# A change to a kernel

A Trainium2 kernel in raw Bass. Each change is traced through the code before it is run; then its result is given, and at the end why.

## The inputs

From the reference program:

~~~python
kernel_name = 'mk_perceiver_d2_seqx_r4_6d7c9e'
~~~

The reference program's inputs, by name, type and shape:

~~~text
x: float32 [1, 128, 256]
ctx_1024: float32 [1, 12544, 256]
mask_BxSxS2_ff1: float32 [1, 128, 12544]
L0_xattn_Wq: float32 [256, 256]
L0_xattn_bq: float32 [256]
L0_xattn_Wk: float32 [256, 256]
L0_xattn_bk: float32 [256]
L0_xattn_Wv: float32 [256, 256]
L0_xattn_bv: float32 [256]
L0_attn_ln1_w: float32 [256]
L0_attn_ln1_b: float32 [256]
L0_attn_q_w: float32 [64, 256]
L0_attn_q_b: float32 [64]
L0_attn_k_w: float32 [64, 256]
L0_attn_k_b: float32 [64]
L0_attn_v_w: float32 [256, 256]
L0_attn_v_b: float32 [256]
L0_attn_o_w: float32 [256, 256]
L0_attn_o_b: float32 [256]
L0_attn_ln2_w: float32 [256]
L0_attn_ln2_b: float32 [256]
L0_attn_f1_w: float32 [1024, 256]
L0_attn_f1_b: float32 [1024]
L0_attn_f2_w: float32 [256, 1024]
L0_attn_f2_b: float32 [256]
L0_ffn_w_gate: float32 [1024, 256]
L0_ffn_w_up: float32 [1024, 256]
L0_ffn_w_down: float32 [256, 1024]
L1_xattn_Wq: float32 [256, 256]
L1_xattn_bq: float32 [256]
L1_xattn_Wk: float32 [256, 256]
L1_xattn_bk: float32 [256]
L1_xattn_Wv: float32 [256, 256]
L1_xattn_bv: float32 [256]
L1_xattn_Wo: float32 [256, 256]
L1_xattn_bo: float32 [256]
L1_attn_time_decay: float32 [256]
L1_attn_time_first: float32 [256]
L1_attn_time_mix: float32 [256]
L1_attn_combined_mix: float32 [256]
L1_attn_Wk: float32 [256, 256]
L1_attn_Wv: float32 [256, 256]
L1_attn_Wr: float32 [256, 256]
L1_attn_Wo: float32 [256, 256]
L1_ffn_w1: float32 [1024, 256]
L1_ffn_conv_w: float32 [1024, 1, 3]
L1_ffn_conv_b: float32 [1024]
L1_ffn_w2: float32 [256, 1024]
~~~

## The kernel

This version passes the check below. Parts that the changes do not touch are left out, as marked.

~~~python
from contextlib import ExitStack
import concourse.bass as bass
from concourse import mybir
ALU = mybir.AluOpType
ACT = mybir.ActivationFunctionType
F32 = mybir.dt.float32
BF16 = mybir.dt.bfloat16
AX_X = mybir.AxisListType.X
P = 128
D = 256
DC = D // P
H = 16
HD = D // H
# ... lines 14 to 17 left out
GT = 8
GK = GT * P
NG = -(-NB // GT)
HALF = GK // 2
VW = 32
FF = 1024
# ... lines 24 to 26 left out
ROUND = 12582912.0
MASK_SCALE = 1e-4
LN_EPS = 1e-5
BLOCKS = 2 * NG
SPLIT = 4
LONE_FROM = 2
def perceiver(nc, a, out):
    with ExitStack() as ctx:
        def sb(name, shape, dt=F32):
            return ctx.enter_context(nc.sbuf_tensor(name, shape, dt))
        signals = {}
        def sig(name):
            if name not in signals:
                signals[name] = ctx.enter_context(nc.semaphore(name))
            return signals[name]
        ps_scores = ctx.enter_context(nc.psum_tensor("ps_scores", [P, 4, 512], F32))
        ps_max = ctx.enter_context(nc.psum_tensor("ps_max", [P, 2, 512], F32))
        ps_proj = ctx.enter_context(nc.psum_tensor("ps_proj", [P, 512], F32))
        ps_out = ctx.enter_context(nc.psum_tensor("ps_out", [P, 512], F32))
# ... lines 46 to 49 left out
        k_full = [sb(f"k_full{b}", [P, DC, GK]) for b in range(3)]
        k_high = [sb(f"k_high{b}", [P, DC, GK], BF16) for b in range(2)]
        values = [sb(f"values{b}", [P, GT, H, VW]) for b in range(2)]
        probs = sb("probs", [P, 4, 8 * P])
        q_pad = sb("q_pad", [P, DC, 2 * P])
        q_high = sb("q_high", [P, DC, 2, P], BF16)
# ... lines 56 to 66 stand in the diff
        ident16 = sb("ident16", [P, P], BF16)
        causal = sb("causal", [P, P])
        ones = sb("ones", [P, P])
        minus16 = sb("minus16", [P, P], BF16)
        wq = [sb(f"wq{l}", [P, DC, D]) for l in range(2)]
        wk = [sb(f"wk{l}", [P, DC, D]) for l in range(2)]
        wv = [sb(f"wv{l}", [P, DC, D]) for l in range(2)]
# ... lines 74 to 88 left out
        def cut(r, sizes):
            at, got = 0, []
# ... lines 91 to 116 left out
        def w_stage(n):
            at = 2 * FF * n if n < 3 else 4 * DC * D + 2 * FF * (n - 3)
            return room_w[:, at:at + 2 * FF]
        PIECE = 512
        PIECES = 2 * FF // PIECE
# ... lines 122 to 134 stand in the diff
            return NB * (m // NG) + GT * (m % NG)
        def halves(m):
            return -(-size(m) // 4)
        def key_units(m):
            return DC * halves(m)
        def value_units(m):
            return -(-size(m) // 2)
# ... lines 142 to 155 left out
        def stage(m, t=0):
            return m + max(0, min(m - NG, 2)) + int(is_split(m) and t >= SPLIT)
        def in_stage(m, t):
            return t - SPLIT if is_split(m) and t >= SPLIT else t
# ... lines 160 to 162 left out
        def tiles_to(s):
            m, first = block_of(s)
            return tile0(m) + (SPLIT if first else size(m))
        def ends_stage(m, t):
            return t == size(m) - 1 or is_split(m) and t == SPLIT - 1
        STAGES_OF = ((0, NG), (NG, BLOCKS + 2))
        CHAINS = {(NG, SPLIT - 2): NG + 1, (NG, 5): NG + 2, (NG + 1, 0): NG + 3}
        def chained(m, t):
            if (m, t) in CHAINS:
                return CHAINS[m, t]
            if m == NG or m % NG + 1 == NG:
                return None
            return stage(m + 1) if t == (CHAIN_AT if size(m + 1) == GT else LONE_FROM) else None
        def rowed(m, t):
            return stage(m, SPLIT) if is_split(m) and t == SPLIT - 1 else stage(m + 1) if t == ROWS_AT and m % NG + 1 < NG else None
# ... lines 178 to 183 left out
        def scores_in(m, t, half):
            if lone(m, t) and t % 2 and half == 0:
                return ps_max[:, :, :]
            return ps_scores[:, 2 * half:2 * half + 2, :]
        def pair_bank(i):
            return (ps_scores[:, 0:2, :], ps_scores[:, 2:4, :], ps_max[:, :, :])[i % 3]
        def max_of(m, j):
            if halves(m) == 1:
# ... lines 192 to 202 stand in the diff
            l, n = divmod(m, NG)
            own, now, ahead = (0, 0, 0), (0, 0, 0), (0, 0, 0)
# ... lines 205 to 207 left out
            elif m == NG + 1:
# ... lines 209 to 212 left out
            elif n + 1 < NG and size(m + 1) < GT:
                now = ((2, 0, 2), (2, 0, 2), (2, 0, 0))[t] if t < 3 else now
            elif n + 1 < NG and t <= CHAIN_AT:
                now = (2, 0, 2 if t < CHAIN_AT else 0)
            if n + 2 < NG and m != NG:
                ahead = (0, 0, 2) if t == CHAIN_AT else (2, 0, 2) if t > CHAIN_AT else ahead
            return own, now, ahead
# ... lines 220 to 227 stand in the diff
                return "w_read", 1
            return None
        for l in range(2):
            done = {NG * l: (2 * H, H)[l]}
            read = {bank: maxima0(NG * l) + (2 * H, H)[l] for bank in range(2)}
# ... lines 233 to 238 left out
            for m in range(NG * l, NG * (l + 1)):
                for t in range(size(m)):
                    counts = count_at(m, t)
                    MAXIMA[m, t] = []
                    for k in range(3):
# ... lines 244 to 248 left out
                        for to, count in zip((m, m + 1, m + 2), counts):
                            at = done.get(to, 0)
# ... lines 251 to 274 left out
        def turn_bank(m, t):
            return ps_proj[:, :] if lone(m, t) else ps_max[:, TURN_BANK[m, t], :]
# ... lines 277 to 313 left out
        def _(sp):
            def need(name, value):
                if value > 0:
                    sp.wait_ge(sig(name), value)
            def row(dst, name, n, said):
                sp.dma_start(dst, a[name].rearrange("(o n) -> o n", o=1).to_broadcast([P, n])).then_inc(sig(said), 16)
            def col(dst, name):
                sp.dma_start(dst, a[name]).then_inc(sig("consts"), 16)
            def load_ctx(m):
                need("v_ready", values0(m - 2))
                need("k_ready", keys0(m - 2))
                first = GT * (m % NG)
                sp.dma_start(ctx_t[m % 3][:, 0:size(m), :, :], a["ctx_t"][:, first:first + size(m)]).then_inc(sig(f"ctx_loaded{m % 3}"), 16)
            def load_first_ctx(half):
                at = slice(4 * half, 4 * (half + 1))
                sp.dma_start(ctx_t[0][:, at, :, :], a["ctx_t"][:, at]).then_inc(sig(f"first_ctx{half}"), 16)
            def load_mask_n(m):
                need("max_free", maxima0(m - 1))
                first = GT * m
                sp.dma_start(three(mask_n[m % 2], GT)[:, 0:size(m), :], a["mask_n"][:, first:first + size(m)]).then_inc(sig(f"mask_n_loaded{m % 2}"), 16)
            def load_mask_t(m):
                need("scores_biased", tile0(m - 1))
                need("bias_added", 2 * tile0(m - 1))
                first = GT * m
                sp.dma_start(three(mask_t[m % 2], GT)[:, 0:size(m), :],
                             a["mask_t"][:, first:first + size(m)].rearrange("p t o q -> p (t o) q")).then_inc(sig(f"mask_t_loaded{m % 2}"), 16)
# ... lines 340 to 404 left out
        def _(pool):
            def need(name, value):
                if value > 0:
                    pool.wait_ge(sig(name), value)
            nc.gpsimd.memset(ident[:, :], 0.0).then_inc(sig("pool_fill"), 1)
            nc.gpsimd.memset(ident16[:, :], 0.0).then_inc(sig("pool_fill"), 1)
            nc.gpsimd.memset(causal[:, :], 1.0).then_inc(sig("pool_fill"), 1)
            pool.wait_ge(sig("pool_fill"), 3)
            for t in (ident, ident16):
                nc.gpsimd.affine_select(out=t[:, :], in_=t[:, :], compare_op=ALU.not_equal, fill=1.0, base=0,
# ... lines 415 to 422 stand in the diff
            pool.wait_ge(sig("values_filled"), 2)
            for b in range(2):
                nc.gpsimd.memset(values[b][:, :, :, HD:HD + 1], 1.0).then_inc(sig("values_filled"), 1)
            def bias(m, part):
# ... lines 427 to 429 left out
                nc.gpsimd.tensor_scalar(t, t, 1.0, 10000.0, ALU.subtract, ALU.mult).then_inc(sig("bias_t"), 1)
            def ternary(i):
                n, step, piece = i // (3 * PIECES), i // PIECES % 3, i % PIECES
                cols = slice(PIECE * piece, PIECE * (piece + 1))
# ... lines 434 to 438 left out
                if step == 0:
                    ins = nc.gpsimd.tensor_scalar(w, w, w_scale[:, n:n + 1], -1.0, ALU.mult, ALU.max)
                elif step == 1:
                    ins = nc.gpsimd.tensor_scalar(w, w, 1.0, ROUND, ALU.min, ALU.add)
                else:
                    ins = nc.gpsimd.tensor_scalar(tern[n][:, cols], w, ROUND, None, ALU.subtract)
                ins.then_inc(sig("tern_rounded"), 1)
            def high(m, c):
# ... lines 447 to 449 left out
                nc.gpsimd.tensor_copy(k_high[m % 2][:, c, keys], k_full[m % 3][:, c, keys]).then_inc(sig("k_high"), 1)
            def add_bias(m, t):
                T = tile0(m) + t
                for k in range(2):
                    pool.wait_ge(sig("scores_copied"), 2 * T + k + 1)
                    if k == 0 and t in (0, 4):
                        pool.wait_ge(sig("bias_t"), 2 * m + 1 + (t > 0))
# ... lines 457 to 471 stand in the diff
                nc.gpsimd.tensor_copy(k_high[0][:, 0, cols], k_full[0][:, 0, cols]).then_inc(sig("first_high"), 1)
            high(0, 1)
            for part in range(2):
                bias(0, part)
# ... lines 476 to 483 stand in the diff
                    if l == 0 and not lone(m, t):
# ... lines 485 to 500 stand in the diff
                            pool.wait_ge(sig("down_ready"), 1)
                        c, k = FC // 2 + m - TAPS_AT, t // 2
# ... lines 503 to 510 stand in the diff
                            if (k, c) == (NG, 0):
                                pool.wait_ge(sig("ln1_applied"), 1)
# ... lines 513 to 529 left out
        def _(act):
            def need(name, value):
                if value > 0:
                    act.wait_ge(sig(name), value)
# ... lines 534 to 556 left out
            def keys_out(m, j, bank=ps_proj):
# ... lines 558 to 562 left out
                nc.scalar.activation(k_full[m % 3][:, oc, half_cols(m, half)], bank[:, 0:width(m)], ACT.Identity,
                                     bias=bk[m // NG][:, oc:oc + 1]).then_inc(sig("k_copied"), 1)
            def values_out(m, u, bank=ps_proj):
                act.wait_ge(sig("v_ready"), values0(m) + u + 1)
                at = tiles_of(u)
                if m > 1:
# ... lines 569 to 586 stand in the diff
                need("pv_done", T - 1)
                for k in range(2):
                    nc.scalar.copy(prob(T, 1)[:, 512 * k:512 * (k + 1)], ps_scores[:, 2 + k, :]).then_inc(sig("scores_copied"), 1)
            def exp_in_place(m, t, half):
                T = tile0(m) + t
                if lone(m, t):
                    act.wait_ge(sig("last_biased"), 2 * lone_at(m, t) + 2 - half)
                else:
                    act.wait_ge(sig(("scores_biased", "bias_added")[half]), (T + 1, 2 * T + 2)[half])
                nc.scalar.activation(prob(T, half), prob(T, half), ACT.Exp).then_inc(sig(f"exp_done{half}"), 1)
            def exp_scores(m, t, half):
                T = tile0(m) + t
# ... lines 599 to 610 stand in the diff
                if keys_at(m, t):
                    keys_out(*keys_at(m, t))
# ... lines 613 to 618 left out
            for l in range(2):
# ... lines 620 to 642 left out
                            abs_sum(u - 7)
# ... lines 644 to 656 stand in the diff
                            projected(m, t)
                        elif l == 0:
# ... lines 659 to 665 stand in the diff
                            exp_in_place(m, t, 1)
                        else:
                            exp_scores(m, t, int(lone(m, t)))
# ... lines 669 to 676 stand in the diff
                    between_out(0)
# ... lines 678 to 682 left out
                    nc.scalar.activation(feat_e, feat_e, ACT.Exp).then_inc(sig("feat_exp"), 1)
# ... lines 684 to 720 left out
            nc.scalar.activation(kk, kk, ACT.Exp).then_inc(sig("k_exp"), 1)
            act.wait_ge(sig("krv_ready"), 2)
            nc.scalar.activation(num, ps_scores[:, 2, 0:D], ACT.Exp, scale=-1.0).then_inc(sig("r_exp"), 1)
            for first in (2 * D, 0):
                act.wait_ge(sig("exponents"), 1 + int(first == 0))
                nc.scalar.activation(ee[:, first:first + 2 * D], dd[:, first:first + 2 * D], ACT.Exp).then_inc(sig("exps"), 1)
# ... lines 727 to 749 left out
        def _(dve):
            links = [0]
            def link(ins):
                links[0] += 1
                ins.then_inc(sig("dve_link"), 1)
                dve.wait_ge(sig("dve_link"), links[0])
            def note(ins):
                links[0] += 1
                ins.then_inc(sig("dve_link"), 1)
            def out_(ins, name, value=1):
                ins.then_inc(sig(name), 1)
                dve.wait_ge(sig(name), value)
            def need(name, value):
                if value > 0:
                    dve.wait_ge(sig(name), value)
            v = nc.vector
            def ln(k, src, dst, then):
# ... lines 767 to 770 left out
                ins = v.tensor_scalar(dst, src, stat[:, 6:7], stat[:, 10:11], ALU.subtract, ALU.mult)
# ... lines 772 to 778 left out
            def ln_quant(k, src, dst, wn, at, name):
                link(v.bn_stats(stat[:, 0:6], src))
                ins = v.bn_aggr(stat[:, 6:8], stat[:, 0:6])
                ins.then_inc(sig("ln_var"), 1)
# ... lines 783 to 786 left out
                dve.wait_ge(sig("dve_link"), links[0])
# ... lines 788 to 793 left out
                for n, w in enumerate(wn):
                    v.tensor_scalar(stat[:, at + n:at + n + 1], stat[:, 33:34], w_inv[:, w:w + 1], None, ALU.mult).then_inc(sig("scales_made"), 1)
# ... lines 796 to 800 left out
            def quant_halves(src, dst, w, at, arrived, name):
# ... lines 802 to 804 left out
                dve.wait_ge(sig("dve_link"), links[0])
# ... lines 806 to 808 left out
                for half in range(2):
                    cols = slice(512 * half, 512 * (half + 1))
                    rounded(src(half), tmp_big(FF)[:, cols], dst[:, cols]).then_inc(sig(name), 1)
                note(v.tensor_scalar(stat[:, at:at + 1], stat[:, 13:14], 1.0 / 127.0, w_inv[:, w:w + 1], ALU.mult, ALU.mult))
                dve.wait_ge(sig("dve_link"), links[0])
            def tmp_big(width):
                return probs[:, 0, 0:width]
            def maximum(m, j):
# ... lines 817 to 821 left out
                if m < NG:
# ... lines 823 to 825 left out
                    ins = v.tensor_tensor_reduce(unread[:, j % 2, 0:width(m)], max_bank(m, j)[:, 0:width(m)], mask_n[m % 2][:, half_cols(m, half)],
                                                 1.0, -3e38, ALU.add, ALU.max, tile_max[:, h, half:half + 1])
                else:
                    ins = v.tensor_reduce(tile_max[:, h, half:half + 1], max_bank(m, j)[:, 0:width(m)], AX_X, ALU.max)
                ins.then_inc(sig("max_free"), 1)
# ... lines 831 to 837 left out
            def chain(m):
                c = sig("max_chain")
                of, first = block_of(m)
                one = first or halves(of) == 1
                dve.wait_ge(sig("max_free"), maxima0(of) + (H if one else 2 * H))
                ins = v.tensor_reduce(block_max[:, :], tile_max[:, :, 0:1] if one else tile_max[:, :, :], AX_X, ALU.max)
                if m < NG:
                    link(ins)
                    ins = v.scalar_tensor_tensor(out=block_max[:, :], in0=block_max[:, :], scalar=1 / MASK_SCALE,
# ... lines 847 to 857 stand in the diff
                out_(v.tensor_scalar(w_mean[:, cols], sums, 1.0 / (FF * D), 1e-5, ALU.mult, ALU.max), "w_read", 1 + cols.start // 3)
                link(v.reciprocal(w_scale[:, cols], w_mean[:, cols]))
                out_(v.tensor_copy(w_inv[:, cols], w_mean[:, cols]), "w_scaled", 1 + cols.start // 3)
# ... lines 861 to 864 left out
            def late_ternary(n):
                w = w_stage(n)
# ... lines 867 to 877 stand in the diff
                    dve.wait_ge(sig("bias_t"), 2 * m + 1 + (t > 0))
                dve.wait_ge(sig("scores_ready"), 2 * T + 1)
                need("pv_done", T - 1)
                v.tensor_tensor(prob(T, 0).rearrange("p (h q) -> p h q", h=8),
                                ps_scores[:, 0:2, :].rearrange("p a (h q) -> p (a h) q", q=P),
                                three(mask_t[m % 2], GT)[:, t, :].unsqueeze(1).to_broadcast([P, 8, P]),
# ... lines 884 to 890 left out
            def bias_last(m, t):
                T = tile0(m) + t
                dve.wait_ge(sig("bias_t"), 2 * m + 1 + (t >= 4))
                need("pv_done", T - 1)
                for half in (1, 0):
                    dve.wait_ge(sig("scores_ready"), 2 * T + 1 + half)
                    v.tensor_tensor(prob(T, half).rearrange("p (h q) -> p h q", h=8),
                                    scores_in(m, t, half).rearrange("p a (h q) -> p (a h) q", q=P),
# ... lines 899 to 905 stand in the diff
            dve.wait_ge(sig("x_loaded"), 16)
            hd = lambda t: t.rearrange("p (h d) -> p h d", h=H)
            for l in range(2):
# ... lines 909 to 916 left out
                for zz in range(2):
                    def of_half(x):
                        return x.rearrange("p (e z d) -> p e z d", z=2, d=HD)[:, :, zz, :]
                    if l == 0:
                        ins = v.tensor_scalar(qz5[:, zz, :, zz, :], of_half(qf), HD ** -0.5, None, ALU.mult)
                    else:
# ... lines 923 to 930 stand in the diff
                        maximum(0, j)
                else:
                    for i in range(H // 2):
# ... lines 934 to 938 left out
                for n in range(NG):
                    m = NG * l + n
                    for t in range(size(m)):
# ... lines 942 to 945 left out
                        if l == 0 and lone(m, t):
# ... lines 947 to 954 stand in the diff
                            dve.wait_ge(sig("consts"), 16 * 10)
                            dve.wait_ge(sig("vectors"), 16 * 5 * DC)
                            note(v.tensor_tensor(xs[0][:, :], xs[0][:, :], bv[:, :], ALU.add))
                            dve.wait_ge(sig("q_bias1"), 16)
                            v.tensor_scalar(bq[1][:, :], bq[1][:, :], HD ** -0.5, None, ALU.mult).then_inc(sig("q_bias_scaled"), 1)
# ... lines 960 to 965 left out
                        if (m, t) == (0, WEIGHTS_AT):
                            weight_scales(turn_bank(m, t)[:, 0:3], slice(0, 3), "w_sums")
                        for k, j in behind_weighing:
                            maximum(k, j)
                        if chained(m, t):
                            chain(chained(m, t))
                        if m + 2 < NG and t in (4, 5):
# ... lines 973 to 981 stand in the diff
                else:
                    link(ins)
                if l == 0:
# ... lines 985 to 1020 left out
                    def gated(half):
                        cols = slice(512 * half, 512 * (half + 1))
# ... lines 1023 to 1033 left out
            dve.wait_ge(sig("dve_link"), links[0])
# ... lines 1035 to 1047 left out
            for c in range(DC):
# ... lines 1049 to 1054 left out
                ins = v.scalar_tensor_tensor(out=xm3[:, c, :], in0=(before, after)[c], scalar=c_mix[:, c:c + 1], in1=xm3[:, c, :],
                                             op0=ALU.mult, op1=ALU.add)
                ins.then_inc(sig("xm_ready"), 1)
# ... lines 1058 to 1064 left out
            dve.wait_ge(sig("dve_link"), links[0])
# ... lines 1066 to 1068 left out
            v.tensor_tensor(d4[:, 3], kk3, pm3[:, :, 1:P + 1], ALU.subtract).then_inc(sig("exponents"), 1)
# ... lines 1070 to 1072 left out
            v.tensor_tensor(d4[:, 1], uk3, three(den), ALU.subtract).then_inc(sig("exponents"), 1)
# ... lines 1074 to 1082 left out
            dve.wait_ge(sig("dve_link"), links[0])
# ... lines 1084 to 1120 left out
        def _(pe):
            mm, tr = nc.tensor.matmul, nc.tensor.transpose
            def need(name, value):
                if value > 0:
                    pe.wait_ge(sig(name), value)
# ... lines 1126 to 1139 left out
            def values_whole(m, u, bank):
                l, at = m // NG, tiles_of(u)
# ... lines 1142 to 1158 left out
            def values_in(m, u, bank=ps_proj):
                l, at = m // NG, tiles_of(u)
# ... lines 1161 to 1185 left out
            def product(m, j, bank):
                c, half, zz, g = max_of(m, j)
                rows = slice(32 * g, 32 * (g + 1))
                mm(bank[:, 0:width(m)], q_high[rows, c, zz, :],
                   k_high[m % 2][rows, c, half_cols(m, half)], start=True, stop=True).then_inc(sig("max_ready"), 1)
            def maximum(m, j):
                J = maxima0(m) + j
                if m == 0 and j in (0, H // 2):
                    pe.wait_ge(sig("first_high"), 1 + j // (H // 2))
# ... lines 1195 to 1215 left out
            def scores(m, t):
                T = tile0(m) + t
                if in_stage(m, t) == 0:
                    pe.wait_ge(sig("max_copied"), stage(m, t) + 1)
# ... lines 1220 to 1225 left out
                elif m < NG:
                    need("scores_biased", T)
                    need("scores_copied", 2 * T)
# ... lines 1229 to 1244 stand in the diff
                if t == 0:
# ... lines 1246 to 1284 stand in the diff
                    return
                if lone(m, t):
# ... lines 1287 to 1304 stand in the diff
                    pe.wait_ge(sig(read_by[0][0]), read_by[0][1])
                read_by[0] = then
            def projections(m, t):
                if keys_at(m, t):
                    k, j = keys_at(m, t)
                    proj_free(("k_copied", keys0(k) + j + 1))
# ... lines 1311 to 1340 left out
            for l in range(2):
# ... lines 1342 to 1374 left out
                else:
                    for i in range(H // 2):
                        pair_maximum(NG, i)
                        if i in BESIDE_AT:
                            beside_in(BESIDE_AT.index(i))
                    beside_read(1)
# ... lines 1381 to 1387 stand in the diff
                    for j in range(FIRST_AHEAD):
                        maximum(1, j)
                    pe.wait_ge(sig("k_copied"), 7)
                for n in range(NG):
                    m = NG * l + n
                    for t in range(size(m)):
# ... lines 1394 to 1404 left out
                        if (m, t) == LATE_AT:
                            proj_free(("w_scaled", 2))
                            pe.wait_ge(sig("late_sums"), 2)
                            mm(ps_proj[:, 0:2], ones[:, :], w_sum[:, 3:5], start=True, stop=True).then_inc(sig("late_w_sums"), 1)
# ... lines 1409 to 1412 left out
                            maximum(k, j)
                if l == 0:
# ... lines 1415 to 1429 stand in the diff
                    turn_apart(xn).then_inc(sig("turned"), 1)
                    pe.wait_ge(sig("turned_copied"), 2)
# ... lines 1432 to 1439 left out
                    mm(ps_proj[:, 0:P], feat_t[0:FEAT, P:2 * P], feat_t[0:FEAT, 0:P], start=True, stop=True).then_inc(sig("att_ready"), 1)
                    pe.wait_ge(sig("att_masked"), 1)
                    pe.wait_ge(sig("v_one"), 1)
                    mm(ps_proj[:, 0:D + 1], att, vone[:, 0:D + 1], start=True, stop=True).then_inc(sig("num_ready"), 1)
# ... lines 1444 to 1480 left out
                    for half in range(2):
                        pe.wait_ge(sig("hq_made"), half + 1)
                        for c in range(4):
                            at = 512 * half + P * c
# ... lines 1485 to 1514 left out
            mm(ps_proj[:, 0:D], three(num)[:, 1, :], w_kvro[:, 3, 1, :], start=False, stop=True).then_inc(sig("rwkv_ready"), 1)
# ... lines 1516 to 1521 left out
            tr(ps_proj[:, 0:P], stat[:, 24:25].to_broadcast([P, P]), ident[:, :]).then_inc(sig("step_rows"), 1)
# ... lines 1523 to 1604 left out
~~~

## The check

Each version is built for the chip and then run in the instruction-level simulator with its race detector on. The run must end, and the outputs must be finite and agree with the reference within bounds. A version can fail by a data race, a semaphore race, a deadlock, NaN or inf, wrong values, a read of memory that it has not written, or a refusal by the build. The simulator fills memory that was never written with NaN and refuses most reads of bytes that still belong to an earlier tile.

## Change 1, to the kernel above

~~~diff
--- before.py
+++ after.py
@@ -56,11 +56,10 @@
         unread = sb("unread", [P, 2, HALF], BF16)
         tile_max = sb("tile_max", [P, H, 2])
         block_max = sb("block_max", [P, H])
-        max_wide = [sb(f"max_wide{b}", [P, 4, 4, 32], BF16) for b in range(2)]
+        max_of_head = [sb(f"max_of_head{b}", [P, H], BF16) for b in range(2)]
         max_rows = [sb(f"max_rows{b}", [P, 4 * P], BF16) for b in range(2)]
-        max_step = [sb(f"max_step{b}", [P, H]) for b in range(2)]
-        decay = [sb(f"decay{b}", [P, H]) for b in range(2)]
-        out_t = sb("out_t", [P, 512])
+        decay = sb("decay", [P, 4 * P])
+        out_t = decay
         acc = sb("acc", [P, H, HD + 1])
         rden = sb("rden", [P, H])
         ident = sb("ident", [P, P])
@@ -122,13 +121,11 @@
         TERN_AT = (1, 2, 5, 7)
         def prob(T, half):
             return probs[:, (2 * T + half) % 4, :]
-        HEADS = [[8 * c + 2 * g + z for c in range(2) for g in (2 * half, 2 * half + 1) for z in range(2)] for half in range(2)]
+        HEADS = [[8 * c + 2 * g + z for z in range(2) for c in range(2) for g in (2 * (half ^ c), 2 * (half ^ c) + 1)] for half in range(2)]
         def place(h):
             return 4 * (h % 8 // 2 % 2) + 2 * (h // 8) + h % 2
         def run_max(m):
-            return max_wide[m % 2][:, :, :, 0:1].rearrange("p (c z) g o -> p c g (z o)", c=DC)
-        def by_head(x):
-            return x[:, :].rearrange("p (c g z) -> p c g z", c=DC, z=2)
+            return max_of_head[m % 2][:, :]
         def size(m):
             return min(GT, NB - GT * (m % NG))
         def tile0(m):
@@ -192,11 +189,13 @@
                 return j // 8, 0, j // 4 % 2, j % 4
             c, half, zz, g = j // 16, j // 8 % 2, j // 4 % 2, j % 4
             return (half, c, zz, g) if is_split(m) else (c, half, zz, g)
-        def sums_turned_in(m, t):
-            return in_stage(m, t) == SUMS_AT and stage(m, t) > STAGES_OF[m // NG][0]
+        def decayed_in(m, t):
+            return in_stage(m, t) == 0 and stage(m, t) > STAGES_OF[m // NG][0]
+        def decays(s):
+            return s - int(s > NG)
         def before_mask(m, t, count):
             return count if m >= NG or m == 0 and count_at(m, t)[1][1] else min(count, 1)
-        SUMS_AT, WEIGHTS_AT = 1, 2
+        WEIGHTS_AT = 2
         CHAIN_AT, ROWS_AT = 6, 7
         FIRST_AHEAD = 2
         def count_at(m, t):
@@ -220,8 +219,6 @@
         MAXIMA, MAX_BANK, MAX_AFTER = {}, {}, {}
         TURN_BANK, TURN_AFTER, BEHIND_TURN = {}, {}, {}
         def turns_in(m, t):
-            if sums_turned_in(m, t):
-                return "acc_added", stage(m, t)
             if rowed(m, t):
                 return "max_copied", rowed(m, t) + 1
             if (m, t) == (0, WEIGHTS_AT):
@@ -415,8 +412,6 @@
                                         pattern=[[-1, P]], channel_multiplier=1).then_inc(sig("idents"), 1)
             nc.gpsimd.affine_select(out=causal[:, :], in_=causal[:, :], compare_op=ALU.is_ge, fill=0.0, base=0,
                                     pattern=[[1, P]], channel_multiplier=-1).then_inc(sig("idents"), 1)
-            for b in range(2):
-                nc.gpsimd.memset(max_wide[b][:, :, :, :], 0.0).then_inc(sig("wide_filled"), 1)
             pool.wait_ge(sig("xn_ready"), 1)
             for b in range(2):
                 nc.gpsimd.memset(values[b][:, :, :, HD:VW], 0.0).then_inc(sig("values_filled"), 1)
@@ -457,15 +452,10 @@
                     p = prob(T, 1)[:, 512 * k:512 * (k + 1)].rearrange("p (h q) -> p h q", h=4)
                     nc.gpsimd.tensor_tensor(p, p, three(mask_t[m % 2], GT)[:, t, :].unsqueeze(1).to_broadcast([P, 4, P]),
                                             ALU.add).then_inc(sig("bias_added"), 1)
-            def max_change(m):
-                pool.wait_ge(sig("max_chain"), 2 * m + 2)
-                need("decay_ready", m - 1)
-                nc.gpsimd.tensor_tensor(by_head(max_step[m % 2]), run_max(m - 1), run_max(m), ALU.subtract).then_inc(sig("max_changes"), 1)
-            def decay_sums(m):
-                pool.wait_ge(sig("decay_ready"), m + 1)
-                need("acc_added", m)
-                nc.gpsimd.tensor_tensor(acc[:, :, :], acc[:, :, :], decay[m % 2][:, :].unsqueeze(2).to_broadcast([P, H, HD + 1]),
-                                        ALU.mult).then_inc(sig("acc_decayed"), 1)
+            def max_change(s):
+                pool.wait_ge(sig("max_copied"), s + 1)
+                need("acc_decayed", decays(s) - 1)
+                nc.gpsimd.tensor_tensor(decay[:, :], max_rows[(s - 1) % 2][:, :], max_rows[s % 2][:, :], ALU.subtract).then_inc(sig("max_changes"), 1)
             for half in range(2):
                 cols = slice(HALF * half, HALF * (half + 1))
                 pool.wait_ge(sig("k_copied"), half + 1)
@@ -476,8 +466,6 @@
             high(1, 0)
             for m in range(BLOCKS):
                 l, n = divmod(m, NG)
-                if n == 0:
-                    max_change(m)
                 if m == 0:
                     high(1, 1)
                 for t in range(size(m)):
@@ -485,16 +473,14 @@
                         add_bias(m, t)
                     if t == 0 and 2 <= m + 1 < BLOCKS and m + 1 not in (NG, NG + 1) and size(m + 1) == GT:
                         high(m + 1, 1)
-                    if in_stage(m, t) == 0 and stage(m, t) > STAGES_OF[l][0]:
-                        decay_sums(stage(m, t) - 1)
                     if 0 < m <= 9 and t in TERN_AT:
                         ternary(4 * (m - 1) + TERN_AT.index(t))
                     if t == 3 and m + 2 < BLOCKS and m + 2 not in (NG, NG + 1):
                         high(m + 2, 0)
                         if size(m + 2) < GT:
                             high(m + 2, 1)
-                    if chained(m, t):
-                        max_change(chained(m, t))
+                    if rowed(m, t):
+                        max_change(rowed(m, t))
                     if TAPS_AT <= m < TAPS_AT + FC // 2 and t in (1, 3, 5):
                         if m == TAPS_AT and t == 1:
                             pool.wait_ge(sig("consts"), 16 * 10)
@@ -503,8 +489,6 @@
                         nc.gpsimd.tensor_scalar(tap(c, k), ident[:, :], conv_w[:, c, k:k + 1], None, ALU.mult).then_inc(sig("taps"), 1)
                     if m + 1 == NG - 1 and t == 4:
                         bias(m + 1, 0)
-                if n == NG - 1:
-                    decay_sums(stage(m, size(m) - 1))
                 if m == NG - 1:
                     for k in (NG, NG + 1):
                         for c in range(DC):
@@ -569,18 +553,17 @@
                     act.wait_ge(sig("pv_done"), tile0(m - 2) + min(at.stop, size(m - 2)))
                 nc.scalar.copy(values[m % 2][:, at, :, 0:HD],
                                bank[:, 0:D * (at.stop - at.start)].rearrange("p (t h d) -> p t h d", h=H, d=HD)).then_inc(sig("v_copied"), 1)
-            def max_out(m):
-                act.wait_ge(sig("max_changes"), m + 1)
-                need("acc_decayed", m - 1)
-                nc.scalar.activation(decay[m % 2][:, :], max_step[m % 2][:, :], ACT.Exp).then_inc(sig("decay_ready"), 1)
-            def rows_out(m, bank=ps_proj[:, :].bitcast(BF16)[:, 0:4 * P]):
+            def decay_out(s):
+                act.wait_ge(sig("max_changes"), decays(s))
+                nc.scalar.activation(decay[:, :], decay[:, :], ACT.Exp).then_inc(sig("decay_ready"), 1)
+            def rows_out(m, bank=ps_proj[:, :]):
                 act.wait_ge(sig("max_turned"), m + 1)
                 if m > 1:
                     act.wait_ge(sig("scores_ready"), 2 * tiles_to(m - 2))
+                    act.wait_ge(sig("max_changes"), decays(m - 1))
                 nc.scalar.copy(max_rows[m % 2][:, :], bank).then_inc(sig("max_copied"), 1)
             def sums_out(m):
                 act.wait_ge(sig("pv_done"), tiles_to(m))
-                need("sums_turned", m)
                 nc.scalar.copy(out_t[:, :], ps_out[:, :]).then_inc(sig("sums_copied"), 1)
             def copy_second(T):
                 act.wait_ge(sig("scores_ready"), 2 * T + 2)
@@ -599,12 +582,9 @@
                 act.wait_ge(sig("scores_ready"), 2 * T + half + 1)
                 need("pv_done", T - 1)
                 nc.scalar.activation(prob(T, half), scores_in(m, t, half).rearrange("p a n -> p (a n)"), ACT.Exp).then_inc(sig(f"exp_done{half}"), 1)
-            def stage_sums(m, t):
-                if in_stage(m, t) == 0 and stage(m, t) > STAGES_OF[m // NG][0]:
-                    sums_out(stage(m, t) - 1)
             def lent_out(m, t):
-                if m >= NG:
-                    stage_sums(m, t)
+                if decayed_in(m, t):
+                    decay_out(stage(m, t))
                 if rowed(m, t):
                     rows_out(rowed(m, t), turn_bank(m, t))
             def projected(m, t):
@@ -644,13 +624,11 @@
                 rows_out(NG * l)
                 if l == 0:
                     first_out(len(FIRST) - 1)
-                max_out(NG * l)
                 for n in range(NG):
                     m = NG * l + n
                     for t in range(size(m)):
                         T = tile0(m) + t
                         if l == 0 and lone(m, t):
-                            stage_sums(m, t)
                             exp_in_place(m, t, 1)
                             exp_in_place(m, t, 0)
                             lent_out(m, t)
@@ -659,7 +637,6 @@
                             copy_second(T)
                             if T == 0:
                                 abs_sum(2)
-                            stage_sums(m, t)
                             lent_out(m, t)
                             exp_in_place(m, t, 0)
                             projected(m, t)
@@ -669,8 +646,6 @@
                             exp_scores(m, t, 1 - int(lone(m, t)))
                             lent_out(m, t)
                             projected(m, t)
-                        if rowed(m, t):
-                            max_out(rowed(m, t))
                 sums_out(STAGES_OF[l][1] - 1)
                 if l == 0:
                     root_table()
@@ -847,11 +822,8 @@
                                                  in1=mask_shift.to_broadcast([P, H]), op0=ALU.mult, op1=ALU.add)
                 ins.then_inc(c, 1)
                 dve.wait_ge(c, 2 * m + 1)
-                if m < 2:
-                    dve.wait_ge(sig("wide_filled"), 2)
                 need("max_turned", m - 1)
-                need("max_changes", m)
-                v.tensor_tensor(run_max(m), by_head(block_max), run_max(m - 1), ALU.max).then_inc(c, 1)
+                v.tensor_tensor(run_max(m), block_max[:, :], run_max(m - 1), ALU.max).then_inc(c, 1)
                 dve.wait_ge(c, 2 * m + 2)
             def weight_scales(sums, cols, ready):
                 dve.wait_ge(sig(ready), 1)
@@ -867,11 +839,16 @@
                 link(v.tensor_scalar(w, w, w_scale[:, n:n + 1], -1.0, ALU.mult, ALU.max))
                 link(v.tensor_scalar(w, w, 1.0, ROUND, ALU.min, ALU.add))
                 v.tensor_scalar(tern[n][:, :], w, ROUND, None, ALU.subtract).then_inc(sig("late_ternary"), 1)
-            def add_sums(m, bank=ps_proj):
-                dve.wait_ge(sig("acc_decayed"), m + 1)
-                dve.wait_ge(sig("sums_turned"), m + 1)
-                v.tensor_tensor(acc[:, :, :], acc[:, :, :], bank[:, :].rearrange("p (h w) -> p h w", h=H)[:, :, 0:HD + 1],
-                                ALU.add).then_inc(sig("acc_added"), 1)
+            def decay_sums(s):
+                dve.wait_ge(sig("decay_ready"), decays(s))
+                dve.wait_ge(sig("pv_done"), tiles_to(s - 1))
+                v.tensor_tensor(ps_out[:, :], ps_out[:, :], decay[:, :], ALU.mult).then_inc(sig("acc_decayed"), 1)
+            def take_sums(l):
+                dve.wait_ge(sig("sums_turned"), l + 1)
+                for c in range(DC):
+                    to = acc[:, H // 2 * c:H // 2 * (c + 1), :].rearrange("p (g z) w -> p z g w", z=2)
+                    note(v.tensor_copy(to, ps_proj[:, 2 * P * c:2 * P * (c + 1)].rearrange("p (z g w) -> p z g w", z=2, g=4)[:, :, :, 0:HD + 1]))
+                dve.wait_ge(sig("dve_link"), links[0])
             def bias_first(m, t):
                 T = tile0(m) + t
                 if t in (0, 4):
@@ -899,7 +876,7 @@
                                     three(mask_t[m % 2], GT)[:, t, :].unsqueeze(1).to_broadcast([P, 8, P]),
                                     ALU.add).then_inc(sig("last_biased"), 1)
             out_(v.memset(ones[:, :], 1.0), "ones_set")
-            link(v.memset(minus16[:, :], -1.0))
+            link(v.memset(minus16[:, :], -1.0 / 32))
             link(v.memset(ln_eps, LN_EPS))
             link(v.memset(mask_shift, -1 / MASK_SCALE))
             link(v.memset(ln_eps2, LN_EPS * LN_EPS))
@@ -923,8 +900,6 @@
                         ins = v.scalar_tensor_tensor(out=qz5[:, zz, :, zz, :], in0=of_half(ps_proj[:, 0:D]), scalar=HD ** -0.5,
                                                      in1=of_half(bq[1][:, :]), op0=ALU.mult, op1=ALU.add)
                     ins.then_inc(sig("qz_ready"), 1)
-                dve.wait_ge(sig("wide_filled"), 2)
-                v.memset(acc[:, :, :], 0.0)
                 link(v.memset(run_max(NG * l - 1), -1e30))
                 if l == 0:
                     for j in range(2 * H):
@@ -947,8 +922,8 @@
                             bias_last(m, t)
                         elif l == 0:
                             bias_first(m, t)
-                        if sums_turned_in(m, t):
-                            add_sums(stage(m, t) - 1, turn_bank(m, t))
+                        if decayed_in(m, t):
+                            decay_sums(stage(m, t))
                         for k, j in behind_scores[early:]:
                             maximum(k, j)
                         if (m, t) == (BIAS_AT, 2):
@@ -973,9 +948,10 @@
                             mask_bias(m + 1, t - 4)
                         for k, j in ahead:
                             maximum(k, j)
-                add_sums(STAGES_OF[l][1] - 1)
-                dve.wait_ge(sig("acc_added"), STAGES_OF[l][1])
-                link(v.reciprocal(rden[:, :], acc[:, :, HD]))
+                take_sums(l)
+                ins = v.reciprocal(rden[:, :], acc[:, :, HD])
+                ins.then_inc(sig("sums_taken"), 1)
+                dve.wait_ge(sig("sums_taken"), l + 1)
                 ins = v.tensor_tensor(hd(xn[:, :] if l else probs[:, 1, 0:D]), acc[:, :, 0:HD], rden[:, :].unsqueeze(2).to_broadcast([P, H, HD]), ALU.mult)
                 if l == 1:
                     out_(ins, "ov_ready")
@@ -1229,16 +1205,19 @@
                 elif m > NG or t > 0:
                     pe.wait_ge(sig("exp_done0"), T - int(spare(m, t)))
                     pe.wait_ge(sig("exp_done1"), T)
-                banks = [scores_in(m, t, g // 2)[:, g % 2, :] for g in range(4)]
-                for g in range(4):
-                    rows = slice(32 * g, 32 * (g + 1))
-                    mm(banks[g], minus16[rows, :], max_rows[stage(m, t) % 2][rows, :], start=True, stop=True)
+                banks = [scores_in(m, t, b // 2)[:, b % 2, :] for b in range(4)]
                 for c in range(DC):
                     for g in range(4):
                         rows = slice(32 * g, 32 * (g + 1))
-                        last = mm(banks[g][:, D * c:D * (c + 1)], k_full[m % 3][rows, c, P * t:P * (t + 1)],
+                        mm(banks[(g + 2 * c) % 4][:, D * c:D * (c + 1)], minus16[rows, :], max_rows[stage(m, t) % 2][rows, D * c:D * (c + 1)],
+                           start=(c == 0), stop=True, skip_group_check=True)
+                for c in range(DC):
+                    for b in range(4):
+                        g = (b + 2 * c) % 4
+                        rows = slice(32 * g, 32 * (g + 1))
+                        last = mm(banks[b][:, D * c:D * (c + 1)], k_full[m % 3][rows, c, P * t:P * (t + 1)],
                                   q_pad[rows, c, :], start=False, stop=True, skip_group_check=True)
-                        if c == DC - 1 and g % 2 == 1:
+                        if c == DC - 1 and b % 2 == 1:
                             last.then_inc(sig("scores_ready"), 1)
             def weigh(m, t):
                 T = tile0(m) + t
@@ -1246,39 +1225,35 @@
                     pe.wait_ge(sig("v_copied"), values0(m + 1))
                     if m == 0:
                         pe.wait_ge(sig("k_copied"), 8)
-                if in_stage(m, t) == 0:
-                    need("sums_copied", stage(m, t))
+                if decayed_in(m, t):
+                    pe.wait_ge(sig("acc_decayed"), decays(stage(m, t)))
+                elif t == 0:
+                    need("sums_copied", m // NG)
                 first = int(lone(m, t))
                 for half in (first, 1 - first):
                     if half == first or m < NG or lone(m, t):
                         pe.wait_ge(sig(f"exp_done{half}"), T + 1)
                     for j, h in enumerate(HEADS[half]):
-                        g, c, o = h % 4, h // 4, place(h)
+                        g, c, o = h // 2 % 4, 2 * (h // 8) + h % 2, place(h)
                         last = mm(ps_out[VW * g:VW * (g + 1), P * c:P * (c + 1)], values[m % 2][:, t, h, :],
-                                  prob(T, half)[:, P * o:P * (o + 1)], start=(in_stage(m, t) == 0 and half == first and j < 4), stop=ends_stage(m, t),
+                                  prob(T, half)[:, P * o:P * (o + 1)], start=(t == 0 and m % NG == 0 and half == first and j < 4), stop=True,
                                   skip_group_check=True)
                     if m < NG and lone(m, t) and half == first:
                         proj_free(None)
                         mm(ps_proj[0:32, 0:P], ident[:, 0:32], ident[:, :], start=True, stop=True)
                 last.then_inc(sig("pv_done"), 1)
-            def turn_sums(m, bank=ps_proj):
-                pe.wait_ge(sig("sums_copied"), m + 1)
+            def turn_sums(l):
+                pe.wait_ge(sig("sums_copied"), l + 1)
                 for c in range(4):
-                    last = tr(bank[:, P * c:P * (c + 1)], out_t[:, P * c:P * (c + 1)], ident[:, :])
+                    last = tr(ps_proj[:, P * c:P * (c + 1)], out_t[:, P * c:P * (c + 1)], ident[:, :])
                 last.then_inc(sig("sums_turned"), 1)
-            def sums_in_quarters(m, bank):
-                pe.wait_ge(sig("sums_copied"), m + 1)
-                for c in range(4):
-                    for g in range(4):
-                        rows = slice(32 * g, 32 * (g + 1))
-                        last = mm(bank[rows, P * c:P * (c + 1)], out_t[:, P * c + 32 * g:P * c + 32 * (g + 1)], ident[:, :], start=True, stop=True)
-                last.then_inc(sig("sums_turned"), 1)
-            def max_in_quarters(m, bank):
+            def turn_max(m, bank):
                 pe.wait_ge(sig("max_chain"), 2 * m + 2)
                 for r in range(4):
                     for g in range(4):
-                        rows = slice(32 * g, 32 * (g + 1))
-                        last = mm(bank[rows, P * r:P * (r + 1)], max_wide[m % 2][:, r, g, :], ident16[:, :], start=True, stop=True)
+                        h = 8 * (r // 2) + 2 * g + r % 2
+                        last = mm(bank[32 * g:32 * (g + 1), P * r:P * (r + 1)], max_of_head[m % 2][:, h:h + 1].to_broadcast([P, 32]), ident16[:, :],
+                                  start=True, stop=True)
                 last.then_inc(sig("max_turned"), 1)
             def turns(m, t):
                 if not turns_in(m, t):
@@ -1287,18 +1262,11 @@
                     proj_free(turns_in(m, t))
                 else:
                     pe.wait_ge(sig("max_free"), TURN_AFTER[m, t])
-                if sums_turned_in(m, t):
-                    sums_in_quarters(stage(m, t) - 1, turn_bank(m, t))
-                elif rowed(m, t):
-                    max_in_quarters(rowed(m, t), turn_bank(m, t))
+                if rowed(m, t):
+                    turn_max(rowed(m, t), turn_bank(m, t))
                 else:
                     pe.wait_ge(sig("abs_sums"), 3)
                     mm(turn_bank(m, t)[:, 0:3], ones[:, :], w_sum[:, 0:3], start=True, stop=True).then_inc(sig("w_sums"), 1)
-            def turn_max(m, bank=ps_proj):
-                pe.wait_ge(sig("max_chain"), 2 * m + 2)
-                for r in range(4):
-                    last = tr(bank[:, :].bitcast(BF16)[:, P * r:P * (r + 1)], max_wide[m % 2][:, r, :, :].rearrange("p g w -> p (g w)"), ident16[:, :])
-                last.then_inc(sig("max_turned"), 1)
             read_by = [None]
             def proj_free(then):
                 if read_by[0]:
@@ -1381,7 +1349,7 @@
                 read_by[0] = ("max_copied", NG * l + 1)
                 if l == 1:
                     idle_products(1, ps_proj)
-                turn_max(NG * l)
+                turn_max(NG * l, ps_proj)
                 if l == 1:
                     beside_read(2)
                 if l == 0:
@@ -1415,15 +1383,15 @@
                     proj_free(None)
                     idle_products(2, ps_proj)
                 weigh(NG * l + NG - 1, size(NG - 1) - 1)
-                proj_free(("acc_added", STAGES_OF[l][1]))
+                proj_free(("sums_taken", l + 1))
                 if l == 1:
                     idle_products(1, ps_max[:, 1, :])
-                turn_sums(STAGES_OF[l][1] - 1)
+                turn_sums(l)
                 if l == 1:
                     idle_products(1, ps_max[:, 1, :])
                 if l == 0:
                     between_in(0, 1, 2)
-                pe.wait_ge(sig("acc_added"), STAGES_OF[l][1])
+                pe.wait_ge(sig("sums_taken"), l + 1)
                 if l == 0:
                     pe.wait_ge(sig("mid_weights"), 16 * 9)
                     pe.wait_ge(sig("ln1_applied"), 1)
~~~

### Trace

**Step 1. Hunks in order.**
- Buffers: `max_wide`, `max_step` and the small `decay` go. `max_of_head` [P,16] BF16 x2 and `decay` [P,512] F32 come in, with `out_t = decay`.
- `HEADS` is reordered, `run_max` becomes a flat [P,H], and `by_head` goes.
- `sums_turned_in` becomes `decayed_in`. `decays(s)` is new and is used as a semaphore count. `turns_in` loses the sums case.
- Pool: the `wide_filled` memsets, `decay_sums` and the old `max_change` calls go. The new `max_change` is called at `rowed`.
- ACT: `max_out` becomes `decay_out`. `rows_out` gains a wait on `max_changes`. `sums_out` runs only at the end of a layer.
- DVE: `decay_sums` works in `ps_out`, `take_sums` is new, `minus16` becomes -1/32, and the clear of `acc` goes.
- PE: `scores` changes its bank mapping, `weigh` its start flags, and the turns use broadcast weights. `sums_taken` is a new semaphore.

**Step 2. Layout of the heads.**
In `scores`, row group g and half c write bank `(g + 2 * c) % 4` at columns 256c, so head 8c+2g+z sits in bank (g+2c)%4 at block 2c+z.
The half is then (g//2 + c)%2. `HEADS` takes g from `2 * (half ^ c)`, which is the same set.
`place(h)` gives 4(g%2)+2c+z, which matches that bank and block. Head 13 has c=1, g=2, z=1: bank 0, half 0, place 0+2+1=3. `HEADS[0]` has 13 in it through c=1, g in (2,3). The layout agrees.

**Step 3. Maxima rows.**
`turn_max` writes `bank[32*g:..., P*r:...]` for h = 8(r//2)+2g+r%2, with a [P,32] broadcast as stationary operand and `ident16` as moving operand. All 32 rows therefore hold that head's maxima.
`scores` multiplies 32 such rows by -1/32 and sums them, giving minus the maximum; -1/32 is exact in bf16.
The column slice `D * c:D * (c + 1)` selects r=2c and 2c+1, the right heads. Values are sound.

**Step 4. Start flags in `scores`.**
All c=0 matmuls with `start=True` come before c=1, so each bank's bits are cleared once. The c=1 columns are then clear and are overwritten, and the key products accumulate.
One concern remains: bank 2 now receives row tile 2 (c=0) and row tile 0 (c=1), with no wait between them. The Trainium skill's PSUM page says different row tiles may not access one bank at the same time, and that software must keep them apart.
Before the change, bank g took row tile g only. This is a possible bank conflict that depends on overlap, so it stays open as a lesser candidate.

**Step 5. Accumulating in `ps_out`.**
`weigh` starts only at `t == 0 and m % NG == 0`, for the first four j. For half 0 those are z=0, c=0 with g=0,1, then c=1 with g=2,3: each quadrant once. Bits are cleared per bank and quadrant, so every later head of the tile overwrites and then accumulates.
DVE's multiply leaves the bits set, by the PSUM page, so later products add onto the decayed sums.
Ordering: DVE waits `pv_done` to `tiles_to(s - 1)`, and PE waits `acc_decayed`. The multiply takes one PSUM input and one SBUF input, which is legal, and its output is F32.

**Step 6. `decay` sharing its bytes with `out_t`.**
`sums_out` waits for the last `pv_done`, and PE's last stage waited for `acc_decayed`, so the last reader is finished.
In layer 1, the first Pool write of `decay` is behind `max_copied` of a later PE turn, which PE issues after `turn_sums(0)`; matmuls complete in order. Closed by `pool.wait_ge(sig("max_copied"), s + 1)`.

**Step 7. Counting `max_changes`.**
The only increment is in `max_change`, called by Pool at `if rowed(m, t)`.
Layer 0: `rowed` returns `stage(m + 1)` at t = 7 when m%NG+1 < NG, so m = 0..NG-2 gives s = 1..NG-1. That is NG-1 increments, in line with `STAGES_OF` giving layer 0 the stages 0..NG-1. The old `if n == 0: max_change(m)` is removed, so s = 0 and s = NG give none; the rows of stage NG come from the direct `rows_out(NG * l)`.
Layer 1: the first is at m = NG, t = SPLIT-1 = 3, where `rowed` gives stage NG+1. That is increment number NG.

`decays(s)` is `s - int(s > NG)`. For s = 1 it is 1, for s = NG-1 it is NG-1, and for s = NG+1 it is NG: all right for real changes. For s = NG, where no change exists, it is NG, although only NG-1 have happened. Does any line evaluate it there?

**Step 8. Uses of `decays`.**
`decay_out`, `decay_sums` and `weigh` use stages under `decayed_in`, which excludes stage NG. `max_change` uses `decays(s) - 1` at its own s; for NG+1 this is NG-1, which is met.
`rows_out(m)` uses `decays(m - 1)`. At m = 2 it needs 1 and gets it. At m = NG it needs NG-1, which is met. At m = NG+1 it needs `decays(NG)` = NG.

**Step 9. Following `rows_out(NG+1)`.**
ACT reaches it in `lent_out(NG, 3)` and executes `act.wait_ge(sig("max_changes"), decays(m - 1))`, waiting for NG. The value is NG-1.
The NG-th increment is Pool's `max_change(NG+1)`, whose first line is `pool.wait_ge(sig("max_copied"), s + 1)`, that is NG+2.
`max_copied` is incremented once per `rows_out`: stages 0..NG make NG+1. Increment NG+2 is the copy at the end of `rows_out(NG+1)`, behind ACT's blocked wait.
So ACT waits for Pool and Pool waits for ACT. The Pool loop is printed whole, and no other call of `max_change` stands in it. With ACT stopped, PE cannot get the maxima or the `exp_done` counts of later tiles, and the run ends there.

**Step 10. Remaining places.**
`take_sums` views `ps_proj` as (z g w) per c: `tr` of block 2c+z leaves columns 32g+w, and `acc` takes them as (g z), head 8c+2g+z. Every element of `acc` is written, so the missing clear is harmless.
`sums_taken` counts 1 and 2, agreeing with `l + 1`. PE's `need("sums_copied", m // NG)` at t=0 asks 1 in layer 1, met by the first `sums_out`.

**Step 11. Weighing.**
The cycle in steps 7 to 9 occurs on every schedule, since it rests on counts alone. The row-tile overlap of step 4 arises earlier in time but is only possible, and the printed pages do not show that the check reports it. The forecast is a deadlock early in layer 1: ACT at `rows_out(NG+1)` against Pool at `max_change(NG+1)`.

Verdict before the run: it deadlocks (chance of passing: 4 in 100).

### Result

The version failed with a data race.

~~~text
PsumBankConflict: PSUM bank conflict (core 0): PE WRITE(ps_scores) and the earlier PE WRITE(ps_scores) both use PSUM bank 2, partitions 0-31, and nothing orders them: the earlier instruction is PE instruction #194 and engine PE is only synchronized with PE instructions through #189. PSUM collision: two Tensor Engine matmuls from different row tiles (stationary operands at SBUF partitions 64 and 0, tiling mode 32x128) write the same PSUM bank quadrant (partitions 0-127 and 0-127) without ordering. The PE array runs different row tiles of one tiling mode concurrently; on trn2 this is NRT error 1004 (PSUM_COLLISION) at 4 or more fp32 columns per matmul and silently wrong sums at 1-2 columns.
Prior Instruction I-6409 :  PE Matmult out=[dt.float32@ps_scores_set+1024:[[2048, 128], [1, 256]]] in=[dt.bfloat16@max_rows0_set+32768:[[512, 32], [1, 256]], dt.bfloat16@minus16_set+8192:[[128, 32], [1, 128]]] start_tensor_calc=True stop_tensor_calc=True tile_size=(32, 128) tile_position=(64, 0) 
Current Instruction I-6411 :  PE Matmult out=[dt.float32@ps_scores_set+1280:[[2048, 128], [1, 256]]] in=[dt.bfloat16@max_rows0_set+256:[[512, 32], [1, 256]], dt.bfloat16@minus16_set:[[128, 32], [1, 128]]] start_tensor_calc=False stop_tensor_calc=True tile_size=(32, 128) tile_position=(0, 0) 
~~~

## Trying a fix

Step 4 found this fault: instructions I-6409 and I-6411 are its row tiles 2 and 0 (SBUF partitions 64 and 0) in bank 2. Each bank needs one row tile, so `HEADS` and the start flags follow. Steps 7 to 9's count, `decays(NG)`, is mended too.

~~~diff
--- before.py
+++ after.py
@@ -122,5 +122,5 @@
         def prob(T, half):
             return probs[:, (2 * T + half) % 4, :]
-        HEADS = [[8 * c + 2 * g + z for z in range(2) for c in range(2) for g in (2 * (half ^ c), 2 * (half ^ c) + 1)] for half in range(2)]
+        HEADS = [[8 * c + 2 * g + z for z in range(2) for c in range(2) for g in (2 * half, 2 * half + 1)] for half in range(2)]
         def place(h):
             return 4 * (h % 8 // 2 % 2) + 2 * (h // 8) + h % 2
@@ -193,5 +193,5 @@
             return in_stage(m, t) == 0 and stage(m, t) > STAGES_OF[m // NG][0]
         def decays(s):
-            return s - int(s > NG)
+            return s - int(s >= NG)
         def before_mask(m, t, count):
             return count if m >= NG or m == 0 and count_at(m, t)[1][1] else min(count, 1)
@@ -1210,13 +1210,12 @@
                     for g in range(4):
                         rows = slice(32 * g, 32 * (g + 1))
-                        mm(banks[(g + 2 * c) % 4][:, D * c:D * (c + 1)], minus16[rows, :], max_rows[stage(m, t) % 2][rows, D * c:D * (c + 1)],
+                        mm(banks[g][:, D * c:D * (c + 1)], minus16[rows, :], max_rows[stage(m, t) % 2][rows, D * c:D * (c + 1)],
                            start=(c == 0), stop=True, skip_group_check=True)
                 for c in range(DC):
-                    for b in range(4):
-                        g = (b + 2 * c) % 4
+                    for g in range(4):
                         rows = slice(32 * g, 32 * (g + 1))
-                        last = mm(banks[b][:, D * c:D * (c + 1)], k_full[m % 3][rows, c, P * t:P * (t + 1)],
+                        last = mm(banks[g][:, D * c:D * (c + 1)], k_full[m % 3][rows, c, P * t:P * (t + 1)],
                                   q_pad[rows, c, :], start=False, stop=True, skip_group_check=True)
-                        if c == DC - 1 and b % 2 == 1:
+                        if c == DC - 1 and g % 2 == 1:
                             last.then_inc(sig("scores_ready"), 1)
             def weigh(m, t):
@@ -1237,5 +1236,5 @@
                         g, c, o = h // 2 % 4, 2 * (h // 8) + h % 2, place(h)
                         last = mm(ps_out[VW * g:VW * (g + 1), P * c:P * (c + 1)], values[m % 2][:, t, h, :],
-                                  prob(T, half)[:, P * o:P * (o + 1)], start=(t == 0 and m % NG == 0 and half == first and j < 4), stop=True,
+                                  prob(T, half)[:, P * o:P * (o + 1)], start=(t == 0 and m % NG == 0 and j < 2), stop=True,
                                   skip_group_check=True)
                     if m < NG and lone(m, t) and half == first:
~~~

Bank g now takes row tile g only, so its matmuls keep queue order. `place` still fits. Each half of `HEADS` covers two quadrants, and `j < 2` clears each once per layer. `decays(NG)` becomes NG-1, which `rows_out(NG+1)` can reach; other stages used keep their counts. The risk is a hidden fault in left-out lines or in the shared `decay` and `out_t` bytes. A pass is likely. Chance of passing: 77 in 100.

The patched version passed the check.

The pass confirms the patched whole, which no chip ran. It cures the conflict. "Each bank needs one row tile" is too strong: a semaphore wait between row tiles would also order them. It gives up the spread of each half's heads over all four output quadrants in `weigh`; a half now reaches two. Neither the key products' loop nor `s - int(s >= NG)` was tested alone, so the deadlock stays unproven by a run.

## Why change 1 failed

The deciding rule stands in the message and in the Trainium skill's PSUM page: different row tiles of one tiling mode run concurrently, and two may not write one bank quadrant unordered. Disjoint columns do not excuse it. Before the change bank g took row group g alone, so no two row tiles met in a bank between one tile's scores and their readers. A chip would be harmed: the page measured error 1004 at 4 or more columns, and these matmuls write 256.

The trace in hindsight. Step 4 named the pair and then left it as "a possible bank conflict that depends on overlap". Step 11 ranked it below the deadlock because the pages "do not show that the check reports it". The check runs a race detector, and such a detector asks whether anything orders the pair; step 4 had already said that no wait stands between them. The loop runs in the first call of `scores`, in layer 0, before stage NG+1. Step 4 also did not test the key products' loop, where `g = (b + 2 * c) % 4` mixes row tiles in the same way.

The cycle of steps 7 to 9 agrees with the printed counts and is likely real, but no run showed it, since the race came first. Step 9 went too far with "The Pool loop is printed whole": lines 513 to 529, which follow `pool.wait_ge(sig("ln1_applied"), 1)`, are left out, so the count of `max_change` calls rests on the printed lines. In the patched version `decays(NG)` is NG-1, which layer 0 supplies.

To carry over. When a change remaps row-group matmuls onto PSUM banks, list for each bank which stationary start partitions write it. Writes from two different row tiles of one tiling mode into one bank and quadrant, with no wait or explicit drain between them that covers the earlier write, are a fault in themselves, even at disjoint columns.
